# A change to a kernel

A Trainium2 kernel in raw Bass. Each change is traced through the code before it is run; then its result is given, and at the end why.

## The inputs

From the reference program:

~~~python
kernel_name = 'mk_xattn_ffn_d2_seqx_r4_1d689b'
~~~

The reference program's inputs, by name, type and shape:

~~~text
x: float32 [4, 1024, 256]
ctx_1024: float32 [4, 77, 256]
mask_BxSxS2_ff0: float32 [4, 1024, 77]
L0_xattn_Wq: float32 [256, 256]
L0_xattn_bq: float32 [256]
L0_xattn_Wk: float32 [256, 256]
L0_xattn_bk: float32 [256]
L0_xattn_Wv: float32 [256, 256]
L0_xattn_bv: float32 [256]
L0_xattn_Wo: float32 [256, 256]
L0_xattn_bo: float32 [256]
L0_ffn_proj_w: float32 [6, 256]
L0_ffn_anchors: float32 [6, 6]
L0_ffn_routing_temp: float32 []
L0_ffn_w1: float32 [6, 256, 128]
L0_ffn_w2: float32 [6, 128, 256]
L1_xattn_w_q: float32 [256, 256]
L1_xattn_w_kv: float32 [256, 32]
L1_xattn_w_concat: float32 [256, 256]
L1_ffn_w1: float32 [256, 1024]
L1_ffn_b1: float32 [1024]
L1_ffn_w2: float32 [1024, 256]
L1_ffn_b2: float32 [256]
~~~

## The kernel

This version passes the check below. Parts that the changes do not touch are left out, as marked.

~~~python
import concourse.bass as bass
from concourse import mybir
from contextlib import ExitStack
F32 = mybir.dt.float32
F32R = mybir.dt.float32r
I32 = mybir.dt.int32
I16 = mybir.dt.int16
U16 = mybir.dt.uint16
ALU = mybir.AluOpType
ACT = mybir.ActivationFunctionType
AX = mybir.AxisListType
B, S, D = 4, 1024, 256
T = 77
H, DH = 16, 16
P = 128
N = 512
NT = N // P
BLOCKS = B * S // N
C = D // P
HC = H // C
PAIRS = HC // 2
E, DE = 6, 128
F = 1024
FC = F // P
# ... lines 25 to 43 left out
class Norm:
# ... lines 45 to 69 left out
    def moments(self, dve, n):
# ... lines 71 to 73 left out
        dve.wait_ge(self.stats_ready, NT * (n + 1))
# ... lines 75 to 77 left out
        dve.wait_ge(self.mv_ready, NT * (n + 1))
        need(dve, self.shift_ready, n)
        nc.vector.tensor_scalar(self.minus_mean[:], self.mv[:, :, 0:1], -1.0, None, ALU.mult)
        nc.vector.tensor_scalar(self.var[:], self.mv[:, :, 1:2], EPS, None, ALU.add).then_inc(self.var_ready, 1)
# ... lines 82 to 88 left out
    def norm(self, act, n):
        need(act, self.turned, C * n)
        act.wait_ge(self.shift_ready, n + 1)
        for t in range(NT):
            last = self.nc.scalar.activation(self.xn[:, t:t + 1, :], self.tile(n, t), ACT.Identity,
                                             bias=self.shift[:, t, :], scale=self.rstd[:, t, :])
        last.then_inc(self.normed, 1)
# ... lines 96 to 100 left out
    def lead(self, act, n, c, bank, xh):
        act.wait_ge(self.turned, C * n + c + 1)
        self.nc.scalar.activation(xh[:, c, :], bank[:, :], ACT.Copy).then_inc(self.xh_ready, 1)
    def rest(self, dve, n, c, bank, xh, xl):
        dve.wait_ge(self.xh_ready, C * n + c + 1)
        self.nc.vector.tensor_tensor(xl[:, c, :], bank[:, :], xh[:, c, :].bitcast(F32), ALU.subtract).then_inc(self.xl_ready, 1)
    def project(self, out, wh, wl, cols, xh, xl, first=True):
# ... lines 108 to 127 left out
class Attention:
    def __init__(self, nc, sem, place, norm, ps, m):
        self.nc, self.norm = nc, norm
        self.W, self.X, self.SC, self.U = ps[0:2], ps[2:4], (ps[4], ps[5], ps[7]), ps[6]
# ... lines 132 to 138 left out
        self.xh, self.xl = place.at("xh", m["xh"], [P, C, N], F32R), place.at("xl", m["xl"], [P, C, N], F32R)
# ... lines 140 to 147 left out
        self.id5, self.zero = place.at("id5", m["id5"], [P, 5 * T], F32R), place.at("zero", m["zero"], [T, 1], F32)
# ... lines 149 to 161 left out
        self.probs = sem("probs")
# ... lines 163 to 189 left out
    def stack_low(self, sp, G):
# ... lines 191 to 193 left out
        sp.dma_start(self.qst[ROWS:P, self.slot(G), :, :].bitcast(F32),
                     self.ml[0:LOW, :].bitcast(F32).unsqueeze(1).to_broadcast([LOW, H // 2, N])).then_inc(self.low_moved, 16)
# ... lines 196 to 208 left out
    def mask_parts(self, pool, G):
# ... lines 210 to 212 left out
        nc.gpsimd.tensor_tensor(self.mh[0:T, :], self.mraw[:], self.zero[:].to_broadcast([T, N]),
                                ALU.add).then_inc(self.mask_ready, 1)
# ... lines 215 to 219 left out
        nc.gpsimd.tensor_tensor(self.mm[0:T, G % 2, :], self.mraw[:], self.zero[:].to_broadcast([T, N]),
                                ALU.add).then_inc(self.mask_ready, 1)
# ... lines 222 to 228 left out
    def leading(self, act, G, c):
        act.wait_ge(self.q_done, C * G + c + 1)
        need(act, self.stacked[c], self.STACK_INC * G)
        if G < BLOCKS:
            self.nc.scalar.activation(self.qh[:, c, :], self.W[c][:, :], ACT.Identity,
                                      bias=self.cols[:, 0, c:c + 1]).then_inc(self.qh_ready, 1)
        else:
            self.nc.scalar.activation(self.qh[:, c, :], self.W[c][:, :], ACT.Copy).then_inc(self.qh_ready, 1)
    def maxima(self, act, G, bank):
        act.wait_ge(self.mt_done, G + 1)
        need(act, self.mt_stacked, 16 * G)
        self.nc.scalar.activation(self.mt[:], bank[0:H, :], ACT.Copy).then_inc(self.mt_ready, 1)
    def exp(self, act, G, i):
        act.wait_ge(self.scores, H * G + i + 1)
        if i % 4 == 0:
            need(act, self.weighed, 4 * G + i // 4 - 1)
        self.nc.scalar.activation(self.pt[0:T, i // 4 % 2, i % 4, :], self.bank_of(G, i)[0:T, :], ACT.Exp).then_inc(self.probs, 1)
    def lead_quotient(self, act, G, c):
        act.wait_ge(self.folded, C * G + c + 1)
        need(act, self.out_done, 2 * G)
        self.nc.scalar.activation(self.oh[:, c, :], self.ot[:, c, :], ACT.Copy).then_inc(self.oh_ready, 1)
    def rest(self, dve, G, c):
        dve.wait_ge(self.qh_ready, C * G + c + 1)
        need(dve, self.stacked[c], self.STACK_INC * G)
        if G < BLOCKS:
            self.nc.vector.scalar_tensor_tensor(self.ql[:, c, :], self.W[c][:, :], self.cols[:, 0, c:c + 1],
                                                self.qh[:, c, :].bitcast(F32), ALU.add, ALU.subtract).then_inc(self.ql_ready, 1)
        else:
            self.nc.vector.tensor_tensor(self.ql[:, c, :], self.W[c][:, :], self.qh[:, c, :].bitcast(F32),
                                         ALU.subtract).then_inc(self.ql_ready, 1)
    def take_maxima(self, dve, G, units, banks):
        for u in units:
            t, c, half = u // 4, u % 4 // 2, u % 2
            dve.wait_ge(self.max_scores, 16 * G + u + 1)
            if u == 0:
                need(dve, self.mt_done, G)
            out = self.mx[:, t, :].rearrange("q (par c p) -> q c p par", par=2, c=C)[:, c, 2 * half:2 * half + 2, :]
            self.nc.vector.reduce_max(out, banks[u % len(banks)][:, 0:4 * T].rearrange("q (p par t) -> q p par t", p=2, par=2),
                                      AX.X).then_inc(self.max_taken, 1)
# ... lines 268 to 283 left out
    def add(self, dve, G, k):
        dve.wait_ge(self.out_done, 2 * G + k + 1)
        start = G % BLOCKS * NT + 2 * k
        tiles = self.norm.x[:, start:start + 2, :]
        self.nc.vector.tensor_tensor(tiles, tiles, self.W[k][:, :].rearrange("p (t d) -> p t d", t=2),
                                     ALU.add).then_inc(self.added, 1)
    def queries(self, pe, layer, G, c):
        pe.wait_ge(self.norm.xl_ready, C * self.ln(G) + C)
        self.norm.project(self.W[c][:, :], layer.wqh, layer.wql, slice(c * P, (c + 1) * P), self.xh, self.xl).then_inc(self.q_done, 1)
    def max_unit(self, pe, layer, G, u, banks):
        t, c, half = u // 4, u % 4 // 2, u % 2
        pe.wait_ge(self.qh_ready, C * G + c + 1)
        if u == 0:
            need(pe, self.mt_ready, G)
        if u >= len(banks):
            pe.wait_ge(self.max_taken, 16 * G + u - len(banks) + 1)
        bank = banks[u % len(banks)][:, 0:4 * T]
        tile = slice(t * P, (t + 1) * P)
        keys = layer.kblk[:, c % layer.kc, self.batch(G), 4 * half:4 * half + 4, :]
        last = self.nc.tensor.matmul(bank, self.qh[:, c, tile], keys, start=True, stop=not layer.masked)
        if layer.masked:
            pe.wait_ge(self.mask_ready, 3 * G + 1)
            last = self.nc.tensor.matmul(bank, self.mh[:, tile], self.id5[:, 0:4 * T], start=False, stop=True)
        last.then_inc(self.max_scores, 1)
    def turn_maxima(self, pe, G, bank):
        pe.wait_ge(self.max_taken, 16 * (G + 1))
        for t in range(NT):
            last = self.nc.tensor.transpose(bank[0:H, t * P:(t + 1) * P], self.mx[:, t, :], self.norm.ident[:, :])
        last.then_inc(self.mt_done, 1)
# ... lines 313 to 330 left out
    def weigh(self, pe, layer, G, q):
        c, par = divmod(q, 2)
        pe.wait_ge(self.probs, H * G + 4 * (q + 1))
# ... lines 334 to 339 left out
    def output(self, pe, layer, G, k):
        nc = self.nc
        pe.wait_ge(self.ol_ready, C * (G + 1))
        if layer.masked:
            nc.tensor.matmul(self.W[k][:, :], self.ones[:, :], self.bias[:].rearrange("r k d -> r (k d)"), start=True, stop=False)
        for t in range(2):
            tile = slice((2 * k + t) * P, (2 * k + t + 1) * P)
            for c in range(C):
                for a, w in ((self.oh, layer.woh), (self.oh, layer.wol), (self.ol, layer.woh)):
                    last = nc.tensor.matmul(self.W[k][:, t * D:(t + 1) * D], a[:, c, tile], w[:, c, :],
                                            start=(not layer.masked and c == 0 and a is self.oh and w is layer.woh),
                                            stop=(c == C - 1 and a is self.ol and (not layer.masked or t == 1)))
        last.then_inc(self.out_done, 1)
class Experts:
    POOLED = (3, 5)
    R = 3
    def __init__(self, nc, sem, place, norm, ps, m):
        self.nc, self.norm = nc, norm
# ... lines 358 to 361 left out
        self.xh = [place.at(f"exh{k}", m[f"exh{k}"], [P, C, N], F32R) for k in range(2)]
        self.xl = [place.at(f"exl{k}", m[f"exl{k}"], [P, C, N], F32R) for k in range(2)]
# ... lines 364 to 381 left out
        self.ex, self.exs = small("ex", [P, NT, E], F32), small("exs", [P, NT, E], F32)
# ... lines 383 to 403 left out
        self.hh_ready = sem("ehh_ready")
# ... lines 405 to 415 left out
    def rest_pooled(self, pool, g, e):
        pool.wait_ge(self.hh_ready, E * g + e + 1)
# ... lines 418 to 425 left out
    def gelu(self, act, g, e):
# ... lines 427 to 430 left out
        self.nc.scalar.activation(self.hh[:, e % self.R, :], self.HID[e % 2][:, :], ACT.Gelu_apprx_tanh).then_inc(self.hh_ready, 1)
    def squash(self, act, g):
        act.wait_ge(self.z_done, g + 1)
        need(act, self.dot_done, g)
        self.nc.scalar.activation(self.q[:], self.RZ[0:E, :], ACT.Tanh, scale=1.0 / 0.3).then_inc(self.q_ready, 1)
# ... lines 436 to 456 left out
    def router(self, dve, g):
# ... lines 458 to 486 left out
    def rest(self, dve, g, e):
        dve.wait_ge(self.hh_ready, E * g + e + 1)
        need(dve, self.out_done, 2 * (E * g + e - self.R + 1))
        self.nc.vector.tensor_tensor(self.hl[:, e % self.R, :], self.h[:, e % 2, :], self.hh[:, e % self.R, :].bitcast(F32),
                                     ALU.subtract).then_inc(self.hl_ready[0], 1)
    def add(self, dve, g, e):
        for k in range(2):
            dve.wait_ge(self.out_done, 2 * (E * g + e) + k + 1)
            need(dve, self.added, 2 * (E * g + e) + k - 1)
            for t in range(2):
                tile = self.norm.tile(g, 2 * k + t)
                part = self.OUT[k][:, t * D:(t + 1) * D].rearrange("p (t d) -> p t d", t=1)
                last = self.nc.vector.scalar_tensor_tensor(tile, part, self.weight[:, g % 2, 2 * k + t, e:e + 1], tile,
                                                           ALU.mult, ALU.add)
            last.then_inc(self.added, 1)
    def project(self, pe, g):
        pe.wait_ge(self.norm.xl_ready, C * (LN_EXP + g + 1))
        need(pe, self.q_ready, g)
        self.norm.project(self.RZ[0:E, :], self.ph, self.pl, slice(0, E), self.xh[g % 2], self.xl[g % 2]).then_inc(self.z_done, 1)
    def compare(self, pe, g):
        pe.wait_ge(self.q_ready, g + 1)
        need(pe, self.logit_ready, g)
        for t in range(NT):
            last = self.nc.tensor.matmul(self.RD[:, t * E:(t + 1) * E], self.q[:, t * P:(t + 1) * P], self.anchors[:, :],
                                         start=True, stop=True)
        last.then_inc(self.dot_done, 1)
    def hidden(self, pe, g, e):
        pe.wait_ge(self.norm.xl_ready, C * (LN_EXP + g + 1))
        need(pe, self.hh_ready, E * g + e - 1)
        self.norm.project(self.HID[e % 2][:, :], self.w1h, self.w1l, slice(e * DE, (e + 1) * DE), self.xh[g % 2],
                          self.xl[g % 2]).then_inc(self.hid_done, 1)
    def output(self, pe, g, e):
        self.wait_rest(pe, g, e)
        for k in range(2):
            need(pe, self.added, 2 * (E * g + e - 1) + k + 1)
            for t in range(2):
                tile = slice((2 * k + t) * P, (2 * k + t + 1) * P)
                for j, (a, w) in enumerate(((self.hh, self.w2h), (self.hh, self.w2l), (self.hl, self.w2h))):
                    last = self.nc.tensor.matmul(self.OUT[k][:, t * D:(t + 1) * D], a[:, e % self.R, tile], w[:, e, :],
                                                 start=(j == 0), stop=(j == 2))
            last.then_inc(self.out_done, 1)
class FeedForward:
    R = 4
    def __init__(self, nc, sem, place, norm, ps, m):
        self.nc, self.norm = nc, norm
# ... lines 532 to 538 left out
        self.xh = [place.at(f"fxh{k}", m[f"fxh{k}"], [P, C, N], F32R) for k in range(2)]
        self.xl = [place.at(f"fxl{k}", m[f"fxl{k}"], [P, C, N], F32R) for k in range(2)]
# ... lines 541 to 579 left out
    def grow(self, pool, k):
        pool.wait_ge(self.part_ready, k + 1)
        need(pool, self.yr_ready, k - 1)
        self.nc.gpsimd.tensor_tensor(self.y[:, k % 2, :], self.part[:, k % 2, :], self.g0[:, k % self.R, :],
                                     ALU.add).then_inc(self.y_ready, 1)
# ... lines 585 to 592 left out
    def leading(self, act, k):
        act.wait_ge(self.y_ready, k + 1)
        need(act, self.yl_ready, k)
        self.nc.scalar.activation(self.YR[:, :], self.y[:, k % 2, :], ACT.Copy, bias=TO_256TH).then_inc(self.yr_ready, 1)
        act.wait_ge(self.yr_ready, k + 1)
        need(act, self.used, k - self.R + 1)
        self.nc.scalar.activation(self.yh[:, k % self.R, :], self.YR[:, :], ACT.Copy, bias=-TO_256TH).then_inc(self.yh_ready, 1)
    def round_output(self, act, g):
        act.wait_ge(self.used, FC * (g + 1))
        for k in range(2):
            need(act, self.added, 2 * (g - 1) + k + 1)
            self.nc.scalar.activation(self.r[:, k, :, :].rearrange("p t d -> p (t d)"), self.OUT[2 * (g % 2) + k][:, :],
                                      ACT.Copy, bias=TO_256TH).then_inc(self.r_ready, 1)
    def early(self, dve, k):
        dve.wait_ge(self.hid_done, k + 1)
        need(dve, self.part_ready, k - self.R + 1)
        need(dve, self.g_ready, k - self.R + 1)
        self.nc.vector.tensor_scalar(self.fixed[:, k % self.R, :], self.HID[k % 2][:, :], TO_FIXED, TO_FIXED, ALU.add,
                                     ALU.subtract).then_inc(self.fixed_ready, 1)
    def interpolate(self, dve, k):
        dve.wait_ge(self.rise_ready, k + 1)
        need(dve, self.y_ready, k - 1)
        self.nc.vector.scalar_tensor_tensor(self.part[:, k % 2, :], self.fractions[:, k % self.R, :, 0], 2.0 ** -16,
                                            self.rise[:, k % 2, :], ALU.mult, ALU.mult).then_inc(self.part_ready, 1)
    def rest(self, dve, k):
        dve.wait_ge(self.yh_ready, k + 1)
        need(dve, self.used, k - self.R + 1)
        self.nc.vector.scalar_tensor_tensor(self.yl[:, k % self.R, :], self.YR[:, :], TO_256TH,
                                            self.yh[:, k % self.R, :].bitcast(F32),
                                            ALU.subtract, ALU.subtract).then_inc(self.yl_ready, 1)
    def add(self, dve, g):
        for k in range(2):
            dve.wait_ge(self.r_ready, 2 * g + k + 1)
            start = g * NT + 2 * k
            tiles = self.norm.x[:, start:start + 2, :]
            self.nc.vector.scalar_tensor_tensor(tiles, self.r[:, k, :, :], TO_256TH, tiles, ALU.subtract,
                                                ALU.add).then_inc(self.added, 1)
    def hidden(self, pe, k):
        g, c = divmod(k, FC)
        pe.wait_ge(self.norm.xl_ready, C * (LN_FFN + g + 1))
        need(pe, self.fixed_ready, k - 1)
        cols = slice(c * P, (c + 1) * P)
        self.nc.tensor.matmul(self.HID[k % 2][:, :], self.bias1[:, cols], self.ones[:, :], start=True, stop=False)
        self.norm.project(self.HID[k % 2][:, :], self.w1h, self.w1l, cols, self.xh[g % 2], self.xl[g % 2],
                          first=False).then_inc(self.hid_done, 1)
    def output(self, pe, k):
        nc = self.nc
        g, c = divmod(k, FC)
        pe.wait_ge(self.yl_ready, k + 1)
        if c == 0:
            need(pe, self.r_ready, 2 * (g - 1))
            for i in range(2):
                nc.tensor.matmul(self.OUT[2 * (g % 2) + i][:, :], self.ones[:, 0:P], self.bias2[:].rearrange("r k d -> r (k d)"),
                                 start=True, stop=False)
        for t in range(NT):
            for a, w in ((self.yh, self.w2h), (self.yh, self.w2l), (self.yl, self.w2h)):
                last = nc.tensor.matmul(self.OUT[2 * (g % 2) + t // 2][:, t % 2 * D:(t % 2 + 1) * D],
                                        a[:, k % self.R, t * P:(t + 1) * P], w[:, c, :], start=False,
                                        stop=(c == FC - 1 and t % 2 == 1 and a is self.yl))
        last.then_inc(self.used, 1)
def memory_map():
# ... lines 654 to 658 left out
    l0 = {"kblk": z, "kst": z + 19712, "vall": z + 39424, "wqh": z + 47616, "wql": z + 49664, "woh": z + 61952,
# ... lines 660 to 665 left out
    l1 = {"wqh": z + 14336, "wql": z + 16384, "woh": z + 32000, "wol": z + 34048, "kst": z + 36096, "vall": z + 38560,
          "kblk": z + 55808, "kt": z + 65664, "kh": z + 66912, "kl": z + 68160}
    m.update({"fw1h": z, "fbias1": z + 8192, "fbias2": z + 12288, "fw1l": z + 18432, "frows": z + 26624, "fsegment": z + 31744,
              "fw2h": z + 39072, "fw2l": z + 47264, "fxh0": z + 65664, "fxl0": z + 69760, "fones": z + 73856,
              "fg0": m["qst"] + 16384, "fg1": m["qst"] + 24576, "ffixed": m["xh"], "fxh1": m["qh"], "fxl1": m["ql"],
              "fyh": m["qst"], "fyl": m["qst"] + 8192, "frise": m["pt"], "fpart": m["pt"] + 4096, "fy": m["pt"] + 8192,
              "fr": m["pt"] + 12288})
    return m, l0, l1
def build(nc, d, out):
    m, at0, at1 = memory_map()
    place = Places(nc)
    with ExitStack() as stack:
        def sem(n):
            return stack.enter_context(nc.semaphore(n))
        ps = [stack.enter_context(nc.psum_tensor(f"bank{i}", [P, N], F32)) for i in range(8)]
        x = place.at("x", m["x"], [P, BLOCKS * NT, D], F32)
# ... lines 682 to 685 left out
        norm = Norm(nc, sem, place, x, ident, m["norm"])
        att = Attention(nc, sem, place, norm, ps, m)
        l0, l1 = Layer(place, "l0_", True, at0), Layer(place, "l1_", False, at1)
        ex = Experts(nc, sem, place, norm, ps, m)
        ff = FeedForward(nc, sem, place, norm, ps, m)
        klowf = place.at("klowf", m["klowf"], [P, 2, T], F32)
        id5f = place.at("id5f", m["id5f"], [P, 5 * T], F32)
# ... lines 693 to 698 left out
        wk0, wv0, wq0, wo0 = (raw(C * D * k, D) for k in range(4))
        ew1 = raw(0, E * DE)
        wk1, wv1, wq1, wo1 = raw(0, P), raw(C * P, DH), raw(C * (P + DH), D), raw(C * (P + DH + D), D)
        fw1 = raw(0, F)
        fw2 = weights[:].rearrange("p (c d) -> p c d", d=D)
        x0_in, x1_in, xr_in = sem("x0_in"), sem("x1_in"), sem("xr_in")
        k_in, q_in, c_in, vo_in = sem("k_in"), sem("q_in"), sem("c_in"), sem("vo_in")
        cleared = sem("cleared")
        kst_clear, kst_const = sem("kst_clear"), sem("kst_const")
        v_clear, pt_clear = sem("v_clear"), sem("pt_clear")
        id5_ready, wqh_ready, wql_ready = sem("id5_ready"), sem("wqh_ready"), sem("wql_ready")
        woh_ready, wol_ready, bias_chain, bias_ready = sem("woh_ready"), sem("wol_ready"), sem("bias_chain"), sem("bias_ready")
        k_done, v_done, v_ready = sem("k_done"), sem("v_done"), sem("v_ready")
        kt_chain, kt_ready = sem("kt_chain"), sem("kt_ready")
        kblk_ready, kblk_more, kst_in = sem("kblk_ready"), sem("kblk_more"), sem("kst_in")
        l1_in, l1_clear, k1_done, kt1_ready, kv1_taken = sem("l1_in"), sem("l1_clear"), sem("k1_done"), sem("kt1_ready"), sem("kv1_taken")
        kl1_ready, kblk1_ready, kst1_in, kst1_const = sem("kl1_ready"), sem("kblk1_ready"), sem("kst1_in"), sem("kst1_const")
# ... lines 716 to 722 stand in the diff
                sp.dma_start(x[:, 0:NT, :], d["x"][:, 0:NT, :]).then_inc(x0_in, 16)
                sp.dma_start(ident[:], d["ident"]).then_inc(q_in, 16)
                sp.dma_start(wq0, rows_of(d["wq0"])).then_inc(q_in, 16)
                sp.dma_start(klowf[96:P, :, :], d["low"]).then_inc(c_in, 16)
# ... lines 727 to 732 stand in the diff
                    for par in range(2):
                        for k, part in enumerate((l0.kh, l0.kl, l0.kh)):
                            sp.dma_start(l0.kst[32 * k + 16 * par:32 * k + 16 * par + 16, c * HC + par:(c + 1) * HC:2, :].bitcast(F32),
                                         part[64 * par:64 * par + 64, c, :].bitcast(F32)).then_inc(kst_in, 16)
                for c in range(C):
                    att.stack_queries(sp, 0, c)
# ... lines 739 to 744 stand in the diff
                        att.stack_low(sp, n)
                        for c in range(C):
# ... lines 747 to 755 left out
                    if G == 2:
                        sp.wait_ge(bias_ready, 1)
                        sp.wait_ge(id5_ready, 1)
# ... lines 759 to 769 left out
                for par in range(2):
                    for k, part in enumerate((l1.kh, l1.kl, l1.kh)):
                        sp.dma_start(l1.kst[32 * k + 16 * par:32 * k + 16 * par + 16, par, :].bitcast(F32),
# ... lines 773 to 791 left out
                for g in range(BLOCKS):
                    sp.wait_ge(ff.added, 2 * (g + 1))
                    sp.dma_start(out[:, g * NT:(g + 1) * NT, :], x[:, g * NT:(g + 1) * NT, :]).then_inc(ff.stored, 16)
                sp.wait_ge(ff.stored, 16 * BLOCKS)
            @block.gpsimd
            def _(pool):
# ... lines 798 to 800 left out
                nc.gpsimd.memset(l0.vall[:], 0.0).then_inc(v_clear, 1)
                pool.wait_ge(v_clear, 1)
                nc.gpsimd.memset(l0.vall[0:T, :, :, DH:DH + 1], 1.0).then_inc(v_clear, 1)
# ... lines 804 to 819 left out
                pool.wait_ge(kt_ready, 1)
                for head in range(H):
                    c, h = divmod(head, HC)
                    nc.gpsimd.tensor_tensor(l0.kblk[:, c, 1:B, h, :],
                                            l0.kh[:, c, T:BT].bitcast(F32).rearrange("p (b t) -> p b t", b=B - 1),
                                            hsel[:, h:h + 1].unsqueeze(2).to_broadcast([P, B - 1, T]), ALU.mult).then_inc(kblk_more, 1)
                    pool.wait_ge(kblk_more, head + 1)
                pool.wait_ge(woh_ready, 1)
                nc.gpsimd.tensor_tensor(l0.wol[:], wo0, l0.woh[:].bitcast(F32), ALU.subtract).then_inc(wol_ready, 1)
                pool.wait_ge(wol_ready, 1)
                for G in range(BLOCKS):
# ... lines 831 to 836 left out
                    if G == 3:
                        pool.wait_ge(bias_ready, 1)
                        pool.wait_ge(id5_ready, 1)
# ... lines 840 to 847 left out
                for g in range(BLOCKS):
# ... lines 849 to 852 left out
                    if g == 1:
                        pool.wait_ge(att.added, 2 * BLOCKS)
                        nc.gpsimd.memset(l1.vall[:], 0.0).then_inc(l1_clear, 1)
                        pool.wait_ge(l1_clear, 1)
                        nc.gpsimd.memset(l1.vall[0:T, :, :, DH:DH + 1], 1.0).then_inc(l1_clear, 1)
                        pool.wait_ge(l1_clear, 2)
                        nc.gpsimd.memset(l1.kst[:].bitcast(F32), 0.0).then_inc(l1_clear, 1)
                        pool.wait_ge(l1_clear, 3)
                    if g == 2:
                        pool.wait_ge(kt1_ready, 2)
                        nc.gpsimd.tensor_tensor(l1.kl[:], l1.kt[:], l1.kh[:].bitcast(F32), ALU.subtract).then_inc(kl1_ready, 1)
                        pool.wait_ge(kl1_ready, 1)
                    if g == 4:
                        pool.wait_ge(wh1_ready, 1)
                        nc.gpsimd.tensor_tensor(l1.wql[:], wq1, l1.wqh[:].bitcast(F32), ALU.subtract).then_inc(wl1_ready, 1)
                        pool.wait_ge(wl1_ready, 1)
                    if g == 5:
                        pool.wait_ge(wh1_ready, 2)
                        nc.gpsimd.tensor_tensor(l1.wol[:], wo1, l1.woh[:].bitcast(F32), ALU.subtract).then_inc(wl1_ready, 1)
# ... lines 872 to 881 left out
                for G in range(BLOCKS, 2 * BLOCKS):
# ... lines 883 to 894 left out
                    if G in (BLOCKS + 4, BLOCKS + 5):
                        for c in range(C):
                            k = 2 * (G - BLOCKS - 4) + c
                            part = slice(2 * k, 2 * k + 2)
# ... lines 899 to 905 left out
                for k in range(BLOCKS * FC):
                    g, c = divmod(k, FC)
# ... lines 908 to 912 left out
                ff.grow(pool, BLOCKS * FC - 1)
            @block.scalar
            def _(act):
# ... lines 916 to 918 left out
                act.dma_start(att.cols[:], d["cols"]).then_inc(k_in, 16)
                act.dma_start(wv0, rows_of(d["wv0"])).then_inc(vo_in, 16)
# ... lines 921 to 953 stand in the diff
                for G in range(BLOCKS):
                    p, n, nm = G - 1, G + 1, G + 2
                    for h in range(H):
                        att.exp(act, G, h)
                        if h < C and n < BLOCKS:
                            att.leading(act, n, h)
# ... lines 960 to 965 left out
                        if h == 12 and n < BLOCKS:
                            att.maxima(act, n, att.X[0])
                        if h in (12, 13) and nm <= BLOCKS:
# ... lines 969 to 977 stand in the diff
                        if g > 0 or e > 1:
# ... lines 979 to 981 left out
                        if e in (2, 3):
                            norm.lead(act, nm, e - 2, ps[e - 2], ex.xh[(g + 1) % 2] if g + 1 < BLOCKS else att.xh)
                        if e == 5 and g + 1 < BLOCKS:
                            ex.squash(act, g + 1)
                        if g == 2 and e == 4:
                            act.wait_ge(k1_done, 1)
                            act.wait_ge(l1_clear, 3)
                            nc.scalar.activation(l1.kt[:, 0, :], ex.RD[:, 64:64 + BT], ACT.Copy, scale=DH ** -0.5).then_inc(kt1_ready, 1)
                            nc.scalar.activation(l1.kh[:, 0, :], ex.RD[:, 64:64 + BT], ACT.Copy, scale=DH ** -0.5).then_inc(kt1_ready, 1)
                            nc.scalar.activation(l1.vall[0:T, :, 0, 0:DH],
                                                 ex.RD[0:T, 384:384 + B * DH].rearrange("t (b d) -> t b d", d=DH),
                                                 ACT.Copy).then_inc(kv1_taken, 1)
                            act.wait_ge(kt1_ready, 2)
                        if g == 3 and e in (1, 2, 3, 4):
                            for h in (2 * (e - 1), 2 * (e - 1) + 1):
                                nc.scalar.activation(l1.kblk[:, 0, :, h, :], l1.kh[:, 0, :].bitcast(F32).rearrange("p (b t) -> p b t", t=T),
                                                     ACT.Copy, scale=hsel[:, h:h + 1]).then_inc(kblk1_ready, 1)
                        if g == 4 and e == 0:
                            act.wait_ge(l1_in, 64)
                            nc.scalar.activation(l1.wqh[:], wq1, ACT.Copy).then_inc(wh1_ready, 1)
                        if g == 4 and e == 4:
                            nc.scalar.activation(l1.woh[:], wo1, ACT.Copy).then_inc(wh1_ready, 1)
                        if g == 5 and e == 4:
                            for par in range(2):
                                rows_at = l1.kst[96:98, par, :]
# ... lines 1007 to 1014 left out
                for G in range(BLOCKS, 2 * BLOCKS):
                    p, n, nm = G - 1, G + 1, LN_ATT1 + G - BLOCKS + 2
                    for h in range(H):
# ... lines 1018 to 1030 left out
                        if G in (BLOCKS + 1, BLOCKS + 2) and h in (7, 14):
# ... lines 1032 to 1036 left out
                            nc.scalar.activation(fw1[part], fw1[part], ACT.Copy, scale=FIXED_ONE).then_inc(ff.w1s_ready, 1)
                            act.wait_ge(ff.w1s_ready, k + 1)
                            nc.scalar.activation(ff.w1h[part], fw1[part], ACT.Copy).then_inc(ff.w1h_ready, 1)
                        if G in (BLOCKS + 4, BLOCKS + 5) and h in (7, 14):
# ... lines 1041 to 1044 left out
                            nc.scalar.activation(ff.w2h[:, part, :], fw2[:, part, :], ACT.Copy).then_inc(ff.w2h_ready, 1)
# ... lines 1046 to 1049 left out
                for k in range(BLOCKS * FC):
                    g, c = divmod(k, FC)
# ... lines 1052 to 1055 left out
                    if k >= 3:
                        ff.leading(act, k - 3)
                    if c == 1 and g + 1 < BLOCKS:
                        norm.norm(act, LN_FFN + g + 1)
                    if c == FC - 1 and g > 0:
                        ff.round_output(act, g - 1)
                    if c in (4, 6) and g + 1 < BLOCKS:
                        norm.lead(act, LN_FFN + g + 1, c // 5, ff.LN, ff.xh[(g + 1) % 2])
                for k in range(BLOCKS * FC - 3, BLOCKS * FC):
                    ff.leading(act, k)
                ff.round_output(act, BLOCKS - 1)
            @block.vector
            def _(dve):
                nc.vector.memset(l0.kst[0:96, :, :].bitcast(F32), 0.0).then_inc(kst_clear, 1)
                dve.wait_ge(x0_in, 16)
                norm.moments(dve, 0)
                dve.wait_ge(wqh_ready, 1)
                nc.vector.tensor_tensor(l0.wql[:], wq0, l0.wqh[:].bitcast(F32), ALU.subtract).then_inc(wql_ready, 1)
                dve.wait_ge(k_in, 64)
                for c in range(C):
                    dve.wait_ge(k_done, c + 1)
                    nc.vector.tensor_scalar(l0.kt[:, c, :], FIRST_MAX[2 + c][:, 0:BT], att.cols[:, 1, c:c + 1], DH ** -0.5,
                                            ALU.add, ALU.mult).then_inc(kt_chain, 1)
# ... lines 1079 to 1087 stand in the diff
                                                       ALU.mult)
# ... lines 1089 to 1097 stand in the diff
                dve.wait_ge(vo_in, 64)
                for k in range(2):
                    nc.vector.tensor_copy(att.bias[0:1, k, :], rows[:, 1, :]).then_inc(bias_chain, 1)
                dve.wait_ge(bias_chain, 2)
# ... lines 1102 to 1110 stand in the diff
                    if n < BLOCKS:
                        for c in range(C):
                            att.rest(dve, n, c)
                        att.take_maxima(dve, n, range(0, 4), att.X)
# ... lines 1115 to 1117 left out
                    if n < BLOCKS:
                        att.take_maxima(dve, n, range(4, 10), att.X)
# ... lines 1120 to 1122 left out
                    if n < BLOCKS:
                        att.take_maxima(dve, n, range(10, 12), att.X)
                    if p >= 0:
                        for k in range(2):
                            att.add(dve, p, k)
                    if n < BLOCKS:
                        att.take_maxima(dve, n, range(12, 16), att.X)
# ... lines 1130 to 1134 left out
                    if nm <= BLOCKS:
                        for c in range(C):
                            norm.rest(dve, nm, c, att.W[c], att.xh if nm < BLOCKS else ex.xh[0], att.xl if nm < BLOCKS else ex.xl[0])
                    att.divide(dve, G, 2)
# ... lines 1139 to 1146 stand in the diff
                    nm = LN_EXP + g + 1
                    for e in range(E):
                        if e not in ex.POOLED and (g > 0 or e > 1):
                            ex.rest(dve, g, e)
                        if e == 2:
                            ex.share(dve, g)
                        if e >= 2:
# ... lines 1154 to 1160 stand in the diff
                                      ex.xl[(g + 1) % 2] if g + 1 < BLOCKS else att.xl)
                        if e == 5:
                            if g + 2 >= BLOCKS:
                                dve.wait_ge(ex.added, 2 * E * (g + 3 - BLOCKS))
# ... lines 1165 to 1176 stand in the diff
                    p, n, nm = G - 1, G + 1, LN_ATT1 + G - BLOCKS + 2
                    if nm < LN_FFN:
# ... lines 1179 to 1182 left out
                    if n < 2 * BLOCKS:
                        for c in range(C):
                            att.rest(dve, n, c)
                        att.take_maxima(dve, n, range(0, 4), att.X)
# ... lines 1187 to 1189 left out
                    if n < 2 * BLOCKS:
                        att.take_maxima(dve, n, range(4, 10), att.X)
                    att.divide(dve, G, 0)
                    if n < 2 * BLOCKS:
                        att.take_maxima(dve, n, range(10, 12), att.X)
                    if p >= BLOCKS:
                        for k in range(2):
                            att.add(dve, p, k)
                    if n < 2 * BLOCKS:
                        att.take_maxima(dve, n, range(12, 16), att.X)
# ... lines 1200 to 1212 left out
                    att.divide(dve, G, 1)
                    att.fold(dve, G, 0)
# ... lines 1215 to 1225 stand in the diff
                    if k >= 2:
                        ff.interpolate(dve, k - 2)
                        ff.early(dve, k)
                    if k == 2:
                        for i in range(2):
                            att.add(dve, 2 * BLOCKS - 1, i)
                    if k >= 4:
                        ff.rest(dve, k - 4)
                    if c in (4, 6) and g + 1 < BLOCKS:
                        norm.rest(dve, LN_FFN + g + 1, c // 5, ff.LN, ff.xh[(g + 1) % 2], ff.xl[(g + 1) % 2])
                    if c == 5 and g + 2 < BLOCKS:
                        dve.wait_ge(att.added, 2 * (BLOCKS + g + 3))
                        norm.moments(dve, LN_FFN + g + 2)
# ... lines 1239 to 1246 stand in the diff
            def _(pe):
                pe.wait_ge(k_in, 64)
                for c in range(C):
                    for k in range(C):
                        last = nc.tensor.matmul(FIRST_MAX[2 + c][:, 0:BT], wk0[:, k, c * P:(c + 1) * P], ctx[:, k, :],
# ... lines 1252 to 1254 left out
                for c in range(C):
                    norm.turn(pe, 0, c, att.W[c])
# ... lines 1257 to 1262 stand in the diff
                    bank = att.SC[b // 2][0:T, D * (b % 2):D * (b % 2) + D]
                    for k in range(C):
                        nc.tensor.matmul(bank, ctx[:, k, b * T:(b + 1) * T], wv0[:, k, :], start=(k == 0), stop=False)
                    last = nc.tensor.matmul(bank, ones_row[:, :], rows[:, 0, :], start=False, stop=True)
                    if b % 2:
                        last.then_inc(v_done, 1)
# ... lines 1269 to 1280 stand in the diff
                for G in range(BLOCKS):
                    p, n, nm = G - 1, G + 1, G + 2
                    for i in range(H):
                        att.score(pe, l0, G, i)
                        if i < C and n < BLOCKS:
                            att.queries(pe, l0, n, i)
                        if i == 1 and p >= 0:
                            att.weigh(pe, l0, p, 3)
                        if 3 <= i <= 10 and n < BLOCKS:
                            if i == 3 and G == 1:
                                pe.wait_ge(kblk_more, H)
                            for u in (2 * (i - 3), 2 * (i - 3) + 1):
                                att.max_unit(pe, l0, n, u, att.X)
                        if i in (8, 9) and p >= 0:
# ... lines 1295 to 1302 left out
                            att.output(pe, l0, p, i - 8)
                        if i in (5, 9, 13):
                            att.weigh(pe, l0, G, i // 4 - 1)
                        if i == 12 and n < BLOCKS:
                            att.turn_maxima(pe, n, att.X[0])
                        if i in (11, 12) and nm <= BLOCKS:
# ... lines 1309 to 1312 left out
                            norm.turn(pe, nm, i - 11, att.W[i - 11])
                        if i in (10, 14) and n == BLOCKS:
                            if i == 10:
                                pe.wait_ge(ex.w1_ready, 1)
# ... lines 1317 to 1332 stand in the diff
                    for e in range(E):
                        if g > 0 or e > 3:
                            ex.hidden(pe, g, e)
                        if e >= 2:
                            ex.output(pe, g, e - 2)
                        elif g > 0:
                            ex.output(pe, g - 1, e + E - 2)
                        if e == 0 and g > 0:
                            if g == 3:
                                pe.wait_ge(kv1_taken, 1)
                            ex.compare(pe, g)
                        if e in (2, 3):
# ... lines 1345 to 1348 left out
                            norm.turn(pe, nm, e - 2, ps[e - 2])
                        if g == 2 and e == 1:
# ... lines 1351 to 1354 left out
                            for b in range(B):
# ... lines 1356 to 1362 left out
                for c in range(C):
                    att.queries(pe, l1, BLOCKS, c)
# ... lines 1365 to 1376 stand in the diff
                pe.wait_ge(kst1_in, 16 * 6)
                pe.wait_ge(kst1_const, 2)
                for G in range(BLOCKS, 2 * BLOCKS):
                    p, n, nm = G - 1, G + 1, LN_ATT1 + G - BLOCKS + 2
                    for i in range(H):
                        if G == BLOCKS and i == 1:
                            pe.wait_ge(ex.added, ALL_EXP)
                        att.score(pe, l1, G, i)
                        if i < C and n < 2 * BLOCKS:
                            att.queries(pe, l1, n, i)
                        if i == 1 and p >= BLOCKS:
                            att.weigh(pe, l1, p, 3)
                        if 3 <= i <= 10 and n < 2 * BLOCKS:
                            for u in (2 * (i - 3), 2 * (i - 3) + 1):
                                att.max_unit(pe, l1, n, u, att.X)
                        if i in (8, 9) and p >= BLOCKS:
# ... lines 1393 to 1396 left out
                            att.output(pe, l1, p, i - 8)
                        if i in (5, 9, 13):
                            att.weigh(pe, l1, G, i // 4 - 1)
                        if i == 12 and n < 2 * BLOCKS:
                            att.turn_maxima(pe, n, att.X[0])
# ... lines 1402 to 1414 left out
                for k in range(BLOCKS * FC):
# ... lines 1416 to 1422 left out
                    if k == 6:
                        pe.wait_ge(att.probs, 2 * H * BLOCKS)
# ... lines 1425 to 1484 left out
~~~

## The check

Each version is built for the chip and then run in the instruction-level simulator with its race detector on. The run must end, and the outputs must be finite and agree with the reference within bounds. A version can fail by a data race, a semaphore race, a deadlock, NaN or inf, wrong values, a read of memory that it has not written, or a refusal by the build. The simulator fills memory that was never written with NaN and refuses most reads of bytes that still belong to an earlier tile.

## Change 1, to the kernel above

~~~diff
--- before.py
+++ after.py
@@ -716,7 +716,7 @@
         wh1_ready, wl1_ready = sem("wh1_ready"), sem("wl1_ready")
         ALL_EXP = 2 * E * BLOCKS
         FIRST_MAX = (ps[2], ps[3], ps[6], ps[7])
-        FIRST_MAX1 = (ps[6], ps[7])
+        FIRST_MAX1 = (ps[6], ps[7], ps[2], ps[3])
         with nc.Block() as block:
             @block.sync
             def _(sp):
@@ -727,6 +727,7 @@
                 sp.dma_start(id5f[:], d["ident5"]).then_inc(c_in, 16)
                 att.load_mask(sp, 0, d["mask"])
                 sp.dma_start(x[:, NT:2 * NT, :], d["x"][:, NT:2 * NT, :]).then_inc(x1_in, 16)
+                sp.dma_start(x[:, 2 * NT:4 * NT, :], d["x"][:, 2 * NT:4 * NT, :]).then_inc(xr_in, 16)
                 sp.wait_ge(kst_clear, 1)
                 sp.wait_ge(kt_ready, 1)
                 for c in range(C):
@@ -739,6 +740,9 @@
                 att.stack_low(sp, 0)
                 att.load_mask(sp, 1, d["mask"])
                 att.stack_maxima(sp, 0)
+                for b in range(2, B):
+                    tiles = slice(2 * b * NT, 2 * (b + 1) * NT)
+                    sp.dma_start(x[:, tiles, :], d["x"][:, tiles, :]).then_inc(xr_in, 16)
                 for G in range(BLOCKS):
                     n = G + 1
                     if n < BLOCKS:
@@ -921,33 +925,30 @@
                 act.dma_start(rows[:], d["rows"]).then_inc(vo_in, 16)
                 act.dma_start(wo0, rows_of(d["wo0"])).then_inc(vo_in, 16)
                 act.dma_start(msel[:], d["minus"]).then_inc(vo_in, 16)
-                for b in range(1, B):
-                    tiles = slice(2 * b * NT, 2 * (b + 1) * NT)
-                    act.dma_start(x[:, tiles, :], d["x"][:, tiles, :]).then_inc(xr_in, 16)
                 act.wait_ge(q_in, 32)
                 nc.scalar.activation(l0.wqh[:], wq0, ACT.Copy).then_inc(wqh_ready, 1)
+                norm.norm(act, 0)
                 act.wait_ge(c_in, 32)
+                nc.scalar.activation(att.id5[:], id5f[:], ACT.Copy).then_inc(id5_ready, 1)
+                for c in range(C):
+                    norm.lead(act, 0, c, att.W[c], att.xh)
+                for c in range(C):
+                    att.leading(act, 0, c)
                 for par in range(2):
                     nc.scalar.activation(l0.kst[96:P, par::2, :].rearrange("p h (b t) -> p h b t", t=T),
                                          klowf[96:P, par, :].unsqueeze(1).unsqueeze(1).to_broadcast([32, HC, B, T]),
                                          ACT.Copy).then_inc(kst_const, 1)
-                nc.scalar.activation(att.id5[:], id5f[:], ACT.Copy).then_inc(id5_ready, 1)
-                norm.norm(act, 0)
-                for c in range(C):
-                    norm.lead(act, 0, c, att.W[c], att.xh)
-                for c in range(C):
-                    att.leading(act, 0, c)
+                att.maxima(act, 0, FIRST_MAX[0])
+                norm.norm(act, 1)
                 act.wait_ge(v_clear, 2)
                 for k in range(2):
                     act.wait_ge(v_done, k + 1)
                     nc.scalar.activation(l0.vall[0:T, 2 * k:2 * k + 2, :, 0:DH],
                                          att.SC[k][0:T, :].rearrange("t (b h d) -> t b h d", b=2, d=DH), ACT.Copy).then_inc(v_ready, 1)
-                norm.norm(act, 1)
+                for c in range(C):
+                    norm.lead(act, 1, c, att.W[c], att.xh)
                 act.wait_ge(vo_in, 64)
                 nc.scalar.activation(l0.woh[:], wo0, ACT.Copy).then_inc(woh_ready, 1)
-                att.maxima(act, 0, FIRST_MAX[0])
-                for c in range(C):
-                    norm.lead(act, 1, c, att.W[c], att.xh)
                 act.wait_ge(pt_clear, 1)
                 act.wait_ge(kblk_more, H)
                 act.wait_ge(kst_in, 16 * 12)
@@ -969,9 +970,9 @@
                             norm.lead(act, nm, h - 12, att.W[h - 12], att.xh if nm < BLOCKS else ex.xh[0])
                 att.lead_quotient(act, BLOCKS - 1, 0)
                 ex.gelu(act, 0, 0)
+                ex.squash(act, 0)
                 att.lead_quotient(act, BLOCKS - 1, 1)
                 ex.gelu(act, 0, 1)
-                ex.squash(act, 0)
                 for g in range(BLOCKS):
                     nm = LN_EXP + g + 1
                     for e in range(E):
@@ -1079,9 +1080,9 @@
                 dve.wait_ge(kt_chain, 2)
                 nc.vector.tensor_copy(l0.kh[:], l0.kt[:]).then_inc(kt_chain, 1)
                 dve.wait_ge(kt_chain, 3)
+                for c in range(C):
+                    norm.rest(dve, 0, c, att.W[c], att.xh, att.xl)
                 nc.vector.tensor_tensor(l0.kl[:], l0.kt[:], l0.kh[:].bitcast(F32), ALU.subtract).then_inc(kt_ready, 1)
-                for c in range(C):
-                    norm.rest(dve, 0, c, att.W[c], att.xh, att.xl)
                 for c in range(C):
                     for h in range(HC):
                         last = nc.vector.tensor_scalar(l0.kblk[:, c, 0, h, :], l0.kh[:, c, 0:T].bitcast(F32), hsel[:, h:h + 1], None,
@@ -1089,9 +1090,9 @@
                 last.then_inc(kblk_ready, 1)
                 for c in range(C):
                     att.rest(dve, 0, c)
+                att.take_maxima(dve, 0, range(16), FIRST_MAX)
                 dve.wait_ge(x1_in, 16)
                 norm.moments(dve, 1)
-                att.take_maxima(dve, 0, range(16), FIRST_MAX)
                 for c in range(C):
                     norm.rest(dve, 1, c, att.W[c], att.xh, att.xl)
                 dve.wait_ge(cleared, 6)
@@ -1102,9 +1103,9 @@
                 for k in range(2):
                     last = nc.vector.tensor_tensor(att.bias[32:33, k, :], rows[:, 1, :], att.bias[0:1, k, :].bitcast(F32), ALU.subtract)
                 last.then_inc(bias_ready, 1)
-                dve.wait_ge(xr_in, 16 * 3)
                 for G in range(BLOCKS):
                     p, n, nm = G - 1, G + 1, G + 2
+                    dve.wait_ge(xr_in, 16 if G < 2 else 16 * 3)
                     if nm >= BLOCKS:
                         dve.wait_ge(att.added, 2 * (nm - BLOCKS + 1))
                     norm.moments(dve, nm)
@@ -1139,8 +1140,9 @@
                 att.divide(dve, BLOCKS - 1, 3)
                 att.fold(dve, BLOCKS - 1, 1)
                 dve.wait_ge(ex.cleared, 2)
-                for e in range(2):
-                    ex.rest(dve, 0, e)
+                ex.rest(dve, 0, 0)
+                ex.router(dve, 0)
+                ex.rest(dve, 0, 1)
                 for k in range(2):
                     att.add(dve, BLOCKS - 1, k)
                 for g in range(BLOCKS):
@@ -1154,7 +1156,7 @@
                             ex.add(dve, g, e - 2)
                         elif g > 0:
                             ex.add(dve, g - 1, e + E - 2)
-                        if e == 0:
+                        if e == 0 and g > 0:
                             ex.router(dve, g)
                         if e in (3, 4):
                             norm.rest(dve, nm, e - 3, ps[e - 3], ex.xh[(g + 1) % 2] if g + 1 < BLOCKS else att.xh,
@@ -1165,12 +1167,12 @@
                             else:
                                 dve.wait_ge(att.added, 2 * (g + 3))
                             norm.moments(dve, nm + 1)
-                for c in range(C):
-                    att.rest(dve, BLOCKS, c)
-                ex.add(dve, BLOCKS - 1, 4)
-                att.take_maxima(dve, BLOCKS, range(0, 8), FIRST_MAX1)
-                ex.add(dve, BLOCKS - 1, 5)
-                att.take_maxima(dve, BLOCKS, range(8, 16), FIRST_MAX1)
+                att.rest(dve, BLOCKS, 0)
+                att.take_maxima(dve, BLOCKS, range(0, 4), FIRST_MAX1)
+                att.rest(dve, BLOCKS, 1)
+                att.take_maxima(dve, BLOCKS, range(4, 16), FIRST_MAX1)
+                for e in (4, 5):
+                    ex.add(dve, BLOCKS - 1, e)
                 for c in range(C):
                     norm.rest(dve, LN_ATT1 + 1, c, att.W[c], att.xh, att.xl)
                 for G in range(BLOCKS, 2 * BLOCKS):
@@ -1215,11 +1217,13 @@
                     if nm <= LN_FFN:
                         for c in range(C):
                             norm.rest(dve, nm, c, att.W[c], att.xh if nm < LN_FFN else ff.xh[0], att.xl if nm < LN_FFN else ff.xl[0])
+                    if n == 2 * BLOCKS:
+                        ff.early(dve, 0)
                     att.divide(dve, G, 2)
+                    if n == 2 * BLOCKS:
+                        ff.early(dve, 1)
                 att.divide(dve, 2 * BLOCKS - 1, 3)
                 att.fold(dve, 2 * BLOCKS - 1, 1)
-                ff.early(dve, 0)
-                ff.early(dve, 1)
                 dve.wait_ge(att.weighed, 4 * 2 * BLOCKS)
                 for k in range(BLOCKS * FC):
                     g, c = divmod(k, FC)
@@ -1239,8 +1243,8 @@
                     if c == FC - 1 and g > 0:
                         ff.add(dve, g - 1)
                 for k in range(BLOCKS * FC - 4, BLOCKS * FC):
-                    if k >= BLOCKS * FC - 2:
-                        ff.interpolate(dve, k)
+                    if k < BLOCKS * FC - 2:
+                        ff.interpolate(dve, k + 2)
                     ff.rest(dve, k)
                 ff.add(dve, BLOCKS - 1)
             @block.tensor
@@ -1257,6 +1261,11 @@
                 pe.wait_ge(wql_ready, 1)
                 for c in range(C):
                     att.queries(pe, l0, 0, c)
+                pe.wait_ge(kblk_ready, 1)
+                pe.wait_ge(id5_ready, 1)
+                for u in range(16):
+                    att.max_unit(pe, l0, 0, u, FIRST_MAX)
+                att.turn_maxima(pe, 0, FIRST_MAX[0])
                 pe.wait_ge(vo_in, 64)
                 pe.wait_ge(cleared, 1)
                 for b in range(B):
@@ -1269,12 +1278,6 @@
                 for c in range(C):
                     pe.wait_ge(att.ql_ready, c + 1)
                     norm.turn(pe, 1, c, att.W[c])
-                pe.wait_ge(kblk_ready, 1)
-                pe.wait_ge(kt_ready, 1)
-                pe.wait_ge(id5_ready, 1)
-                for u in range(16):
-                    att.max_unit(pe, l0, 0, u, FIRST_MAX)
-                att.turn_maxima(pe, 0, FIRST_MAX[0])
                 pe.wait_ge(kst_in, 16 * 12)
                 pe.wait_ge(kst_const, 2)
                 pe.wait_ge(v_ready, 2)
@@ -1317,16 +1320,16 @@
                                 pe.wait_ge(att.mt_ready, BLOCKS)
                             ex.hidden(pe, 0, i // 14)
                 att.weigh(pe, l0, BLOCKS - 1, 3)
-                ex.hidden(pe, 0, 2)
                 pe.wait_ge(ex.router_ready, 1)
                 pe.wait_ge(att.unfolded, 4 * BLOCKS)
                 ex.project(pe, 0)
+                ex.hidden(pe, 0, 2)
+                pe.wait_ge(att.probs, H * BLOCKS)
+                ex.compare(pe, 0)
                 ex.hidden(pe, 0, 3)
                 for k in range(2):
                     pe.wait_ge(att.added, 2 * (BLOCKS - 2) + k + 1)
                     att.output(pe, l0, BLOCKS - 1, k)
-                pe.wait_ge(att.probs, H * BLOCKS)
-                ex.compare(pe, 0)
                 pe.wait_ge(ex.w2_ready, 1)
                 for g in range(BLOCKS):
                     nm = LN_EXP + g + 1
@@ -1365,12 +1368,11 @@
                 ex.output(pe, BLOCKS - 1, 4)
                 pe.wait_ge(kblk1_ready, HC)
                 pe.wait_ge(ex.logit_ready, BLOCKS)
-                for u in range(8):
-                    att.max_unit(pe, l1, BLOCKS, u, FIRST_MAX1)
-                ex.output(pe, BLOCKS - 1, 5)
-                for u in range(8, 16):
+                pe.wait_ge(ex.hh_ready, E * BLOCKS)
+                for u in range(16):
                     att.max_unit(pe, l1, BLOCKS, u, FIRST_MAX1)
                 att.turn_maxima(pe, BLOCKS, FIRST_MAX1[0])
+                ex.output(pe, BLOCKS - 1, 5)
                 for c in range(C):
                     pe.wait_ge(att.ql_ready, C * BLOCKS + c + 1)
                     norm.turn(pe, LN_ATT1 + 1, c, att.W[c])
~~~

### Trace

1. Hunks in order.
 - `FIRST_MAX1` grows from (ps[6], ps[7]) to (ps[6], ps[7], ps[2], ps[3]).
 - Sync: the `x` load of tiles 2*NT:4*NT moves here, before `kst_clear`. The loads for b=2,3 follow `stack_maxima`. All three increment `xr_in`.
 - Scalar prologue: the `xr_in` loads go, and `norm.norm`, `id5`, `lead`, `leading`, `maxima(0)` and `norm.norm(1)` move earlier.
 - Scalar: `squash(0)` moves before the second `lead_quotient`.
 - Vector prologue: `norm.rest(0)` precedes `kl`, and `take_maxima(0)` precedes `moments(1)`.
 - Vector: `dve.wait_ge(xr_in, 16 * 3)` becomes `16 if G < 2 else 16 * 3` inside the loop.
 - Vector: `router(0)` sits between two `ex.rest` calls.
 - Vector: `rest`, `take_maxima` and the last expert adds are reordered at block 8.
 - Vector: `ff.early(0)` and `ff.early(1)` move into the last attention iteration, and the final `interpolate` calls come two trips earlier.
 - Tensor: the first max units come earlier without `kt_ready`, `project(0)` and `compare(0)` come earlier, and the block 8 max units run together behind `hh_ready`.

2. `FIRST_MAX1`, G=8. Does bank 2 or 3 still hold expert hidden values at u=2 or 3? The `mt_ready` wait ahead of the first `ex.hidden` fits HID in banks 2 and 3, though its assignment is left out. The new line `pe.wait_ge(ex.hh_ready, E * BLOCKS)` asks for 48, the increment of `gelu(7,5)`, and `gelu` carries its increment on the ACTIVATE that reads `HID[e % 2]`. That is the guard `hidden` itself uses. For reuse, u=4 waits `max_taken` >= 16*8+4-4+1 = 129, the take of u=0; u=15 waits 140, the take of u=11. The reader indexes `banks[u % len(banks)]` with the same tuple, so u=15 is bank 3 on both sides. At G=9, u=0 waits `mt_ready` >= 9, after all takes of G=8. Ordered.

3. Does the block 8 order on the vector queue close a cycle? Vector runs `rest(8,0)`, takes 0..3, `rest(8,1)`, takes 4..15, then adds 4 and 5. Unit 2 has c=1 and waits `qh_ready` >= 18, which comes from the scalar `leading(8,1)` and not from `rest(8,1)`. `ex.output(7,5)` waits `added` >= 2*46+k+1, so it needs add 4. Add 4 stands after the takes, and the takes need only matmuls issued before that output. Add 5 then waits `out_done` 95 and 96. No cycle in the printed lines.

4. First max units. Removing `kt_ready` raises the question of banks 6 and 7, which vector reads as `FIRST_MAX[2 + c]` to form `kt`. `kblk_ready` remains. Its producer stands behind `dve.wait_ge(kt_chain, 3)`, whose first two increments are those bank reads. `id5_ready` also remains, and `mask_ready` is waited inside `max_unit`. Covered.

5. Prologue cycle. Scalar issues `norm(0)`, `lead(0)`, `leading(0)`, then `maxima(0)`, which waits `mt_done` 1. Tensor gets there after `queries(0)` and 16 units; vector feeds it through `norm.rest(0)`, `kblk`, `att.rest(0)` and 16 takes. `norm(1)` waits `turned` 2 and `shift_ready` 2, and vector's `moments(1)` follows the takes without needing scalar's value copies. Tensor's value products follow `turn_maxima`. Then `lead(1)` waits for turns that stand after `ql_ready`. The order is acyclic.

6. Expert start. `project(0)` now precedes `hidden(0,2)`. `squash(0)` waits `z_done` 1, `compare(0)` waits `q_ready` 1 and `probs` 128, and `router(0)` follows `ex.rest(0,0)`. `hidden(0,3)` needs `hh_ready` 2, from `gelu(0,1)` behind the second quotient. That quotient's `fold` stands in vector's queue before `ex.rest(0,0)`. No circular wait appears.

7. FFN ends. At the tail, k=60 issues `interpolate(62)`, waiting `rise_ready` 63 and `y_ready` 61; k=61 issues `interpolate(63)`, waiting 64 and 62. `grow(61)` needs `yr_ready` 60, and `leading(59)` needs `yl_ready` 59, produced by `rest(58)` in the main loop. The part slots are thus free. For `early(0)`, `ffixed` lies on `m["xh"]`, and `hid_done` 1 comes on the tensor queue after the queries that read `att.xh`. The tensor position of the early `hidden` calls is left out (lines 1402 to 1414), so their interleave is not settled here.

8. Now `xr_in`. Sync queues three loads, each `.then_inc(xr_in, 16)`: blocks 2 and 3; then, after `att.stack_maxima(sp, 0)`, blocks 4 and 5 and blocks 6 and 7. Tile ranges are 8:16, 16:24 and 24:32, so every tile is still loaded. The totals are 16, 32, 48. G=0 waits for 16 and calls `moments(dve, 2)`, reading tiles 8 to 11; G=1 reads 12 to 15; G=2 waits for 48.

9. Can the 16 be met by something other than the first load? The Trainium skill, DMA page, says up to 16 engines each post +1 independently, that completion is not FIFO per issuing engine, and that a wait on a semaphore shared by two DMAs in flight can pass before the earlier has landed. Here 10 posts from the first load plus 6 from the second make 16 with parts of tiles 8 to 15 absent. The same sync queue gives no order.

10. Does a wait separate the first load's completion from the second's issue? The load itself raises only `xr_in`, and its printed waits are the vector ones in the loop. The intervening sync waits, `kst_clear`, `kt_ready` and those around stacking, concern other transfers; elapsed time makes the first load likely finished but is no dependency. Before the change the only threshold was 48, the full total, which no subset can meet. Block 1 has its own `x1_in`. So the wait for 16 can be met by different increments.

11. Weighing. Banks and queues close where printed. The shared `xr_in` with a partial threshold does not, on any reading of the printed synchronisation. The resulting stale read of `x` would depend on timing, but the ambiguous wait itself is structural and a race detector should report it first. The forecast is a semaphore race at `dve.wait_ge(xr_in, 16 if G < 2 else 16 * 3)`. Some doubt stays over how strictly the detector treats loads on one queue.

Verdict before the run: it fails with a semaphore race (chance of passing: 17 in 100).

### Result

The version failed with a semaphore race.

~~~text
SemaphoreRace: DVE (I-3841) waits for semaphore $184 xr_in >= 16, which can be met by SP (I-174) (incremented it to 16) and also by SP (I-207) (incremented it to 48): on hardware the wait may pass after either.
~~~

## Trying a fix

Steps 9 and 10 found this fault. I-3841 is the vector wait for `xr_in` >= 16; I-174 fits the first load, I-207 the last. One cure is to issue the second load only after the first completes; a sync wait supplies that and keeps the early threshold.

~~~diff
--- before.py
+++ after.py
@@ -741,4 +741,5 @@
                 att.load_mask(sp, 1, d["mask"])
                 att.stack_maxima(sp, 0)
+                sp.wait_ge(xr_in, 16)
                 for b in range(2, B):
                     tiles = slice(2 * b * NT, 2 * (b + 1) * NT)
~~~

Only the first load can meet the sync wait, since the other two stand behind it in the same program. Their increments are then ordered after the increment that the vector wait counts, and 48 stays the full total. The new wait depends on a load already issued, so it closes no cycle. What remains is a second fault hidden behind this one, for instance in the early feed-forward steps, whose matmul positions are left out. Chance of passing: 84 in 100.

The patched version passed the check.

The run confirms that the wait closes the fault and that no second one stood behind it in this check; the patched version was not run on a chip. It is a cure: 16 now means the first load. Given up is the overlap of that load with the later two, and sync issues nothing further until it lands. A semaphore of its own, as block 1 has in `x1_in`, would also mend it. The forecast's doubt about the early feed-forward steps rested on left-out lines.

## Why change 1 failed

The deciding rule is that a wait for at least a count names a particular load only if no uncounted increment can come before both the wait and the increments that it counts. The checker's message reports this rule broken, and the Trainium skill's DMA page agrees on a semaphore shared by loads in flight. Before the change, the full total of 48 protected these reads, since no smaller set of their increments reaches it. On a chip, stale tiles could be read; that was not run.

The trace in hindsight. Steps 9 and 10 decided it. One step has false words: step 10 says `kst_clear` and `kt_ready` "concern other transfers", but the first is raised by a vector memset and the second by a vector `tensor_tensor`, so neither is a transfer, though neither reports the `x` load. Step 10's remark on the waits around stacking and step 7's early `hidden` calls rest on left-out lines. The result settles the doubt in step 11 about loads on one queue: the checker does object. The message pairs the first load with the instruction that brought the semaphore to its full total, while step 9 worked with the second load. The patched version adds just the wait whose absence step 10 found.

To carry over. When a change turns a wait for the full total of several DMAs on one semaphore into a wait for part of it, check that each increment which the wait does not count is ordered after that wait or after the increments that it counts. A wait for the counted loads before the later ones are issued gives that order; sharing the issuing queue does not.
